# A change to a kernel

A Trainium2 kernel in Tile for eight cores. Each change is traced through the code before it is run; then its result is given, and at the end why.

## The reference

~~~python
import numpy as np
import jax
import jax.numpy as jnp
def _softmax(x, axis=-1):
    return jax.nn.softmax(x, axis=axis)
def _gelu(x):
    return jax.nn.gelu(x, approximate=True)
def _silu(x):
    return jax.nn.silu(x)
def _sigmoid(x):
    return jax.nn.sigmoid(x)
def _layernorm(x, axis=-1, eps=1e-05):
    m = jnp.mean(x, axis=axis, keepdims=True)
    v = jnp.var(x, axis=axis, keepdims=True)
    return (x - m) / jnp.sqrt(v + eps)
def _scatter_add(tgt, idx, src, axis=0):
    return tgt.at[idx].add(src)
def _segment_sum(src, seg, n):
    return jax.ops.segment_sum(src, seg, n)
kernel_name = 'mk_seq_preln_d1_jaxref_r8_125019'
def setup_float32(seed: int=0):
    np.random.seed(seed)
    _w = jnp.asarray
    def _L0_attn_setup():
        import jax, jax.numpy as jnp
        import numpy as np
        B, S, HID = (1, 256, 512)
        NH, NKV = (32, 8)
        HD = HID // NH
        GROUPS = NH // NKV
        ROPE_THETA = 10000.0
        def _rope_cos_sin(seq_len, head_dim, dtype=jnp.float32):
            inv_freq = 1.0 / ROPE_THETA ** (jnp.arange(0, head_dim, 2, dtype=jnp.float32) / head_dim)
            t = jnp.arange(seq_len, dtype=jnp.float32)
            freqs = jnp.outer(t, inv_freq)
            emb = jnp.concatenate([freqs, freqs], axis=-1)
            return (jnp.cos(emb).astype(dtype), jnp.sin(emb).astype(dtype))
        def _rotate_half(x):
            x1, x2 = jnp.split(x, 2, axis=-1)
            return jnp.concatenate([-x2, x1], axis=-1)
        def _apply_rope(x, cos, sin):
            return x * cos[None, None] + _rotate_half(x) * sin[None, None]
        key = jax.random.key(0)
        k1, k2, k3, k4, k5 = jax.random.split(key, 5)
        return {'hidden_states': jax.random.normal(k1, (B, S, HID), jnp.float32), 'Wq': jax.random.normal(k2, (NH * HD, HID), jnp.float32) * 0.02, 'Wk': jax.random.normal(k3, (NKV * HD, HID), jnp.float32) * 0.02, 'Wv': jax.random.normal(k4, (NKV * HD, HID), jnp.float32) * 0.02, 'Wo': jax.random.normal(k5, (HID, NH * HD), jnp.float32) * 0.02}
    _L0_attn_in = _L0_attn_setup()
    def _L0_ffn_setup():
        import jax, jax.numpy as jnp
        import numpy as np
        HIDDEN = 512
        INTER = 1376
        key = jax.random.key(0)
        k0, k1, k2, k3 = jax.random.split(key, 4)
        scale_h = 1.0 / np.sqrt(HIDDEN)
        scale_i = 1.0 / np.sqrt(INTER)
        return {'x': jax.random.normal(k0, (4, 32, HIDDEN), dtype=jnp.float32), 'w_gate': jax.random.normal(k1, (INTER, HIDDEN), dtype=jnp.float32) * scale_h, 'w_up': jax.random.normal(k2, (INTER, HIDDEN), dtype=jnp.float32) * scale_h, 'w_down': jax.random.normal(k3, (HIDDEN, INTER), dtype=jnp.float32) * scale_i}
    _L0_ffn_in = _L0_ffn_setup()
    _d = {'L0_attn_hidden_states': _L0_attn_in['hidden_states'], 'L0_attn_Wq': _L0_attn_in['Wq'], 'L0_attn_Wk': _L0_attn_in['Wk'], 'L0_attn_Wv': _L0_attn_in['Wv'], 'L0_attn_Wo': _L0_attn_in['Wo'], 'L0_ffn_w_gate': _L0_ffn_in['w_gate'], 'L0_ffn_w_up': _L0_ffn_in['w_up'], 'L0_ffn_w_down': _L0_ffn_in['w_down']}
    _x0 = _d['L0_attn_hidden_states']
    _d['L0_attn_hidden_states'] = jax.random.normal(jax.random.fold_in(jax.random.key(0), 1), (2, 1024, 512), dtype=_x0.dtype)
    del _x0
    return _d
def reference_float32(L0_attn_hidden_states, L0_attn_Wq, L0_attn_Wk, L0_attn_Wv, L0_attn_Wo, L0_ffn_w_gate, L0_ffn_w_up, L0_ffn_w_down):
    def _L0_attn_ref(hidden_states, Wq, Wk, Wv, Wo):
        import jax, jax.numpy as jnp
        import numpy as np
        B, S, HID = (1, 256, 512)
        NH, NKV = (32, 8)
        HD = HID // NH
        GROUPS = NH // NKV
        ROPE_THETA = 10000.0
        def _rope_cos_sin(seq_len, head_dim, dtype=jnp.float32):
            inv_freq = 1.0 / ROPE_THETA ** (jnp.arange(0, head_dim, 2, dtype=jnp.float32) / head_dim)
            t = jnp.arange(seq_len, dtype=jnp.float32)
            freqs = jnp.outer(t, inv_freq)
            emb = jnp.concatenate([freqs, freqs], axis=-1)
            return (jnp.cos(emb).astype(dtype), jnp.sin(emb).astype(dtype))
        def _rotate_half(x):
            x1, x2 = jnp.split(x, 2, axis=-1)
            return jnp.concatenate([-x2, x1], axis=-1)
        def _apply_rope(x, cos, sin):
            return x * cos[None, None] + _rotate_half(x) * sin[None, None]
        bsz, q_len, _ = hidden_states.shape
        q = (hidden_states @ Wq.T).reshape(bsz, q_len, NH, HD).transpose(0, 2, 1, 3)
        k = (hidden_states @ Wk.T).reshape(bsz, q_len, NKV, HD).transpose(0, 2, 1, 3)
        v = (hidden_states @ Wv.T).reshape(bsz, q_len, NKV, HD).transpose(0, 2, 1, 3)
        cos, sin = _rope_cos_sin(q_len, HD, hidden_states.dtype)
        q = _apply_rope(q, cos, sin)
        k = _apply_rope(k, cos, sin)
        k = jnp.repeat(k, GROUPS, axis=1)
        v = jnp.repeat(v, GROUPS, axis=1)
        scale = 1.0 / jnp.sqrt(jnp.asarray(HD, hidden_states.dtype))
        logits = jnp.einsum('bhqd,bhkd->bhqk', q, k) * scale
        causal = jnp.tril(jnp.ones((q_len, q_len), dtype=bool))
        logits = jnp.where(causal[None, None], logits, jnp.finfo(logits.dtype).min)
        attn = jax.nn.softmax(logits, axis=-1)
        out = jnp.einsum('bhqk,bhkd->bhqd', attn, v)
        out = out.transpose(0, 2, 1, 3).reshape(bsz, q_len, NH * HD)
        return out @ Wo.T
    def _L0_ffn_ref(x, w_gate, w_up, w_down):
        import jax, jax.numpy as jnp
        import numpy as np
        HIDDEN = 512
        INTER = 1376
        gate = jax.nn.silu(jnp.einsum('bsh,ih->bsi', x, w_gate))
        up = jnp.einsum('bsh,ih->bsi', x, w_up)
        return jnp.einsum('bsi,hi->bsh', gate * up, w_down)
    x = L0_attn_hidden_states
    x = x + _L0_attn_ref(_layernorm(x, axis=-1), L0_attn_Wq, L0_attn_Wk, L0_attn_Wv, L0_attn_Wo)
    x = x + _L0_ffn_ref(_layernorm(x, axis=-1), L0_ffn_w_gate, L0_ffn_w_up, L0_ffn_w_down)
    return x
_drawn_inputs = setup_float32
def setup_float32(seed=0):
    import zlib
    import numpy as np
    out = dict(_drawn_inputs(seed))
    spreads = {}
    factors = {'L0_attn_Wq': 8.0, 'L0_attn_Wk': 8.0, 'L0_attn_Wv': 2.691, 'L0_attn_Wo': 2.788}
    for name, (base, spread) in spreads.items():
        noise = np.random.default_rng([zlib.crc32(name.encode()), seed]).standard_normal(out[name].shape)
        drawn = base * np.exp(spread * noise) if base else spread * noise
        out[name] = jnp.asarray(drawn.astype(out[name].dtype))
    for name, factor in factors.items():
        out[name] = (out[name] * factor).astype(out[name].dtype)
    return out
def setup_inputs():
    return {k: jnp.asarray(v).astype(jnp.bfloat16) for k, v in setup_float32(0).items()}
def reference(**inputs):
    out = reference_float32(**{k: v.astype(jnp.float32) for k, v in inputs.items()})
    return jax.tree.map(lambda v: v.astype(jnp.bfloat16), out)
~~~

## The kernel

This version passes the check below.

~~~python
from contextlib import ExitStack
import numpy as np
import ml_dtypes
from concourse import bass, mybir
from concourse.libnrt import PhysicalAddress, get_dma_mask_from_physical, logical_to_physical_core_id
F32 = mybir.dt.float32
BF = mybir.dt.bfloat16
FP = mybir.dt.float16
I32 = mybir.dt.int32
AF = mybir.ActivationFunctionType
OP = mybir.AluOpType
AX = mybir.AxisListType
NEG = -1.0e9
GUESS = 28.0
THRESH = 0.2495
GROUPS = [list(range(8))]
def input_shard_spec():
    return {"L0_attn_hidden_states": ("core_a", None, None)}
def _tables():
    inv = 1.0 / 10000.0 ** (np.arange(0, 16, 2, dtype=np.float32) / 16.0)
    t = np.arange(1024, dtype=np.float32)
    fr = np.outer(t, inv)
    cos = np.concatenate([np.cos(fr), np.cos(fr)], -1)
    sin = np.concatenate([-np.sin(fr), np.sin(fr)], -1)
    cs = np.stack([cos, sin], 1).astype(np.float16)
    kcs = np.ascontiguousarray(cs.reshape(8, 128, 2, 16).transpose(1, 2, 0, 3))
    qcs = np.ascontiguousarray(cs.reshape(2, 128, 4, 2, 16).transpose(2, 1, 3, 0, 4))
    v = np.arange(32)
    p = np.arange(128)
    L = np.zeros((4, 128, 128), np.float32)
    for i in range(4):
        m = (4 * v[:, None] + i < p[None]) & (p[None] <= 4 * v[:, None] + i + 4)
        L[i] = np.tile(np.where(m, NEG, 0.0), (4, 1))
    R = np.tile(np.where(v[:, None] >= v[None], 1.0, 0.0), (4, 1))
    tt = np.arange(128)
    kk = np.arange(512)
    M = np.stack([np.where(kk[None] <= 4 * tt[:, None] + i, 0.0, NEG) for i in range(4)])
    pos = 4 * tt[None] + np.arange(4)[:, None]
    sh = np.select([pos < 1, pos < 2, pos < 4, pos < 8, pos < 16, pos < 32], [0.0, 6.0, 11.0, 16.0, 20.0, 24.0], GUESS) / 8.0
    G = np.stack([sh, -sh], -1).astype(np.float32)
    bf = ml_dtypes.bfloat16
    return G, kcs, qcs, L.astype(bf), R.astype(bf), M.astype(bf), np.eye(128, dtype=np.float32)
def kernel(tc, ins, outs):
    nc = tc.nc
    x = ins["L0_attn_hidden_states"]
    wq, wk, wv, wo = (ins["L0_attn_W" + s] for s in "qkvo")
    wg, wu, wd = ins["L0_ffn_w_gate"], ins["L0_ffn_w_up"], ins["L0_ffn_w_down"]
    out = outs[0]
    pid = nc.partition_id()
    own = pid % 4
    G_h, kcs_h, qcs_h, L_h, R_h, M_h, eye = _tables()
    dram = lambda a, n: nc.inline_tensor(a, name=n)
    kcs_d, qcs_d = dram(kcs_h, "kcs_d"), dram(qcs_h, "qcs_d")
    G_d = dram(G_h, "G_d")
    L_d, R_d, M_d = dram(L_h, "L_d"), dram(R_h, "R_d"), dram(M_h, "M_d")
    eyef_d = dram(eye.astype(np.float16), "eyef_d")
    eyeb_d = dram(eye.astype(ml_dtypes.bfloat16), "eyeb_d")
    with ExitStack() as es:
        sb = es.enter_context(tc.sbuf_pool(name="sb", bufs=1))
        wk_ = es.enter_context(tc.sbuf_pool(name="wk", bufs=2))
        pp = es.enter_context(tc.sbuf_pool(name="pp", bufs=4))
        sps = es.enter_context(tc.psum_pool(name="sps", bufs=3))
        spo = es.enter_context(tc.psum_pool(name="spo", bufs=1))
        spm = es.enter_context(tc.psum_pool(name="spm", bufs=1))
        def wide(dt=F32):
            return sps.tile([128, 2, 512 if dt == F32 else 1024], dt, name="S", tag="S")
        def bank(shape, dt=F32, big=False):
            if big:
                return sps.tile(shape, dt, name="S", tag="S")
            return spm.tile(shape, dt, name="mp", tag="misc")
        xT = sb.tile([128, 4, 1024], BF, name="xT")
        wkvT = sb.tile([128, 4, 256], BF, name="wkvT")
        wqT = sb.tile([128, 4, 512], BF, name="wqT")
        woT = sb.tile([128, 4, 512], BF, name="woT")
        wgT = sb.tile([128, 4, 1376], BF, name="wgT")
        wuT = sb.tile([128, 4, 1376], BF, name="wuT")
        wdT = sb.tile([128, 11, 512], BF, name="wdT")
        xo = sb.tile([128, 2, 512], BF, name="xo")
        kcs = sb.tile([128, 2, 8, 16], FP, name="kcs")
        qcs = sb.tile([128, 2, 2, 16], FP, name="qcs")
        Lm = sb.tile([128, 128], BF, name="Lm")
        Rm = sb.tile([128, 32], BF, name="Rm")
        Mk = sb.tile([128, 512], BF, name="Mk")
        idf = sb.tile([128, 128], FP, name="idf")
        idb = sb.tile([128, 128], BF, name="idb")
        onesb = sb.tile([128, 128], BF, name="onesb")
        Gs = sb.tile([128, 2, 2], F32, name="Gs")
        mhalf = sb.tile([128, 4], F32, name="mhalf")
        x0 = x[0]
        xor = x0.rearrange("(c t four) h -> t c (four h)", c=2, four=4)[:, :, bass.ds(own * 512, 512)]
        nc.vector.memset(mhalf[:], -0.5)
        nc.vector.memset(Gs[:, 1, 0:1], GUESS / 8.0)
        nc.vector.memset(Gs[:, 1, 1:2], -GUESS / 8.0)
        hot = sb.tile([128, 512], BF, name="hot")
        junk = sb.tile([128, 4], F32, name="junk")
        nc.vector.memset(onesb[:], 1.0 / 512.0)
        nc.vector.memset(hot[:], 0.0)
        nc.sync.dma_start_transpose(wkvT[:, :, 0:128], wk[:, :])
        nc.sync.dma_start_transpose(wqT[:], wq[:, :])
        nc.sync.dma_start_transpose(xT[:, :, 0:512], x0[0:512, :])
        nc.sync.dma_start_transpose(wkvT[:, :, 128:256], wv[:, :])
        nc.sync.dma_start_transpose(xT[:, :, 512:1024], x0[512:1024, :])
        nc.sync.dma_start(Mk[:], M_d.rearrange("i t k -> t i k")[:, bass.ds(own, 1), :])
        nc.sync.dma_start(Lm[:], L_d.rearrange("i t k -> t i k")[:, bass.ds(own, 1), :])
        nc.sync.dma_start(Rm[:], R_d[:])
        nc.sync.dma_start(idb[:], eyeb_d[:])
        nc.sync.dma_start_transpose(woT[:], wo[:, :])
        nc.sync.dma_start_transpose(wgT[:], wg[:, :])
        nc.sync.dma_start_transpose(wuT[:], wu[:, :])
        nc.sync.dma_start_transpose(wdT[:, 0:10, :], wd[:, 0:1280])
        nc.sync.dma_start_transpose(wdT[:, 10:11, :], wd[:, 1248:1376])
        nc.scalar.dma_start(xo[:, 0:1, :], xor[:, 0:1, :])
        nc.gpsimd.dma_start(idf[:], eyef_d[:])
        nc.gpsimd.dma_start(qcs[:], qcs_d.rearrange("i t a c d -> t i (a c d)")[:, bass.ds(own, 1), :])
        nc.gpsimd.dma_start(kcs[:], kcs_d[:])
        nc.gpsimd.dma_start(xo[:, 1:2, :], xor[:, 1:2, :])
        nc.gpsimd.dma_start(Gs[:, 0:1, :], G_d.rearrange("i t k -> t i k")[:, bass.ds(own, 1), :])
        KT = [sb.tile([128, 2, 512], FP, name=f"KT{b}") for b in range(2)]
        V = [sb.tile([128, 4, 8, 32], BF, name=f"V{b}") for b in range(2)]
        ktok = [sb.tile([128, 4, 8, 32], FP, name=f"ktok{b}") for b in range(2)]
        qtok = [sb.tile([128, 32, 32], FP, name=f"qtok{c}") for c in range(2)]
        qsel = [sb.tile([128, 2, 4, 32], FP, name=f"qsel{c}") for c in range(2)]
        for b in range(2):
            nc.vector.memset(qtok[b][:, :, 16:32], 0.0)
            nc.vector.memset(qsel[b][:, :, :, 16:32], 0.0)
            nc.vector.memset(ktok[b][:, :, :, 17:32], 0.0)
            nc.vector.memset(ktok[b][:, :, :, 16:17], 32.0)
            nc.vector.memset(V[b][:, :, :, 17:32], 0.0)
            nc.vector.memset(V[b][:, :, :, 16:17], 1.0)
        class Stats:
            def __init__(self, n, name):
                self.n = n
                self.st = sb.tile([128, n, 6], F32, name=name + "_st")
                self.mv = sb.tile([128, n, 2], F32, name=name + "_mv")
                self.rs = sb.tile([128, n], F32, name=name + "_rs")
            def bn(self, k, src):
                nc.vector.bn_stats(self.st[:, k, :], src)
            def rstd(self):
                for k in range(self.n):
                    nc.vector.bn_aggr(self.mv[:, k, :], self.st[:, k, :])
                nc.vector.tensor_scalar(self.rs[:], self.mv[:, :, 1], 1e-5, None, OP.add)
                nc.gpsimd.tensor_tensor(self.rs[:], self.rs[:], mhalf[:, 0:self.n], OP.pow)
                return self
        wC = sb.tile([128, 4, 256], FP, name="wkvC")
        def centred(a, eng):
            cs = slice(128 * a, 128 * a + 128)
            mp = wide()
            for c in range(4):
                nc.tensor.matmul(mp[:, 0, 0:128], onesb[:], wkvT[:, c, cs], start=c == 0, stop=c == 3)
            yield
            mean = mp[:, 0, 0:128]
            if eng is nc.gpsimd:
                wm = sb.tile([128, 128], F32, name="wm")
                nc.scalar.copy(wm[:], mean)
                mean = wm[:]
                yield
            eng.tensor_tensor(wC[:, :, cs], wkvT[:, :, cs], mean.unsqueeze(1).to_broadcast([128, 4, 128]), OP.subtract)
        def kv_project(b, pv, a, tiles=range(4)):
            cs = slice(128 * a, 128 * a + 128)
            for k in tiles:
                kt = 4 * b + k
                for c in range(4):
                    nc.tensor.matmul(pv[:, k, cs], xT[:, c, kt * 128:(kt + 1) * 128], wC[:, c, cs],
                                     start=c == 0 and k % 2 == 0 and (a == 0 or b == 1), stop=c == 3, skip_group_check=True)
        kraws = [sb.tile([128, 4, 8, 16], FP, name=f"kraw{b}") for b in range(2)]
        kcss = [sb.tile([128, 2, 4, 16], FP, name=f"kcs{b}") for b in range(2)]
        def kv_rope(b, eng, lo, n):
            ks = slice(lo, lo + n)
            kraw = kraws[b]
            t1 = sb.tile([128, n, 8, 16], FP, name=f"kt1{b}{lo}")
            t2 = sb.tile([128, n, 8, 16], FP, name=f"kt2{b}{lo}")
            eng.tensor_tensor(t1[:], kraw[:, ks], kcss[b][:, 0, ks, :].unsqueeze(2).to_broadcast([128, n, 8, 16]), OP.mult)
            for d, s in ((slice(0, 8), slice(8, 16)), (slice(8, 16), slice(0, 8))):
                eng.tensor_tensor(t2[:, :, :, d], kraw[:, ks, :, s], kcss[b][:, 1, ks, d].unsqueeze(2).to_broadcast([128, n, 8, 8]), OP.mult)
            eng.tensor_tensor(ktok[b][:, ks, :, 0:16], t1[:], t2[:], OP.add)
        def k_transpose(b, tp):
            for h in range(2):
                for k in range(4):
                    nc.tensor.transpose(tp[:, h, k, :], ktok[b][:, k, 4 * h:4 * h + 4, :], idf[:])
        sq = [sb.tile([128, 4, 512], BF, name=f"xsq{b}") for b in range(2)]
        krs = [sb.tile([128, 4], F32, name=f"krs{b}") for b in range(2)]
        def square(b, c, eng):
            src = xT[:, c, 512 * b:512 * b + 512]
            if eng is nc.scalar:
                nc.scalar.activation(sq[b][:, c], src, AF.Square)
            else:
                eng.tensor_tensor(sq[b][:, c], src, src, OP.mult)
        def sums(b, a, st):
            for k in range(4):
                for c in range(4):
                    src = sq[b][:, c, k * 128:(k + 1) * 128] if a else xT[:, c, 512 * b + k * 128:512 * b + (k + 1) * 128]
                    nc.tensor.matmul(st[:, b, a, k:k + 1], src, onesb[:, 0:1], start=b == 0 and a == 0 and k == 0 and c == 0, stop=c == 3, skip_group_check=True)
        def krstd(b, st):
            m, rs = sb.tile([128, 4], F32, name=f"km{b}"), krs[b]
            nc.vector.tensor_copy(m[:], st[:, b, 0, :])
            yield
            nc.vector.tensor_tensor(m[:], m[:], m[:], OP.mult)
            yield
            nc.vector.scalar_tensor_tensor(rs[:], st[:, b, 1, :], 1e-5, m[:], OP.add, OP.subtract)
            nc.gpsimd.tensor_tensor(rs[:], rs[:], mhalf[:], OP.pow)
        def kscale(b, eng):
            eng.tensor_tensor(kcss[b][:], kcs[:, :, 4 * b:4 * b + 4, :], krs[b][:].unsqueeze(1).unsqueeze(3).to_broadcast([128, 2, 4, 16]), OP.mult)
        def v_out(b, pv):
            for k in range(4):
                nc.scalar.activation(V[b][:, k, :, 0:16], pv[:, k, 128:256].rearrange("p (g d) -> p g d", d=16), AF.Identity, scale=krs[b][:, k:k + 1])
        wq5 = wqT[:].rearrange("p k (h g j d) -> p k h j g d", h=2, g=4, j=4)
        def transpose4(src, dt, idt, name, eng=None):
            tp = bank([128, 4, 128], dt)
            for k in range(4):
                nc.tensor.transpose(tp[:, k, :], src[:, k * 128:(k + 1) * 128], idt[:])
            t = wk_.tile([128, 4, 128], dt, name=name)
            (eng or nc.vector.tensor_copy)(t[:], tp[:])
            yield
            return t
        def q_norm(c, st):
            xn = wk_.tile([128, 512], FP, name="xn")
            nc.vector.tensor_scalar(xn[:], xo[:, c, :], st.mv[:, 0, 0:1], st.rs[:, 0:1], OP.subtract, OP.mult)
            return xn
        def q_project(c, xnT):
            mp = bank([128, 32, 16], F32, True)
            for h in range(2):
                for k in range(4):
                    nc.tensor.matmul(mp[:, 16 * h:16 * h + 16, :].rearrange("p (j g) d -> p j g d", g=4), xnT[:, k, :], wq5[:, k, h],
                                     start=k == 0 and h == 0, stop=k == 3, skip_group_check=True)
            return mp
        def q_out(c, mp, both=True):
            qraw = wk_.tile([128, 32, 16], FP, name="qraw")
            sq = wk_.tile([128, 32, 16], F32, name="sq")
            nc.scalar.copy(qraw[:], mp[:])
            if both:
                nc.scalar.activation(sq[:], mp[:], AF.Square)
            return qraw, sq
        def q_rope(c, qraw):
            q = qtok[c]
            t1 = wk_.tile([128, 32, 16], FP, name="qo1")
            t2 = wk_.tile([128, 32, 16], FP, name="qo2")
            nc.vector.tensor_tensor(t1[:], qraw[:], qcs[:, 0, c, :].unsqueeze(1).to_broadcast([128, 32, 16]), OP.mult)
            yield
            for d, s in ((slice(0, 8), slice(8, 16)), (slice(8, 16), slice(0, 8))):
                nc.vector.tensor_tensor(t2[:, :, d], qraw[:, :, s], qcs[:, 1, c, d].unsqueeze(1).to_broadcast([128, 32, 8]), OP.mult)
                yield
            nc.vector.tensor_tensor(q[:, :, 0:16], t1[:], t2[:], OP.add)
        def q_back(c, sq):
            q, big = qtok[c], c == 0
            n2 = wk_.tile([128, 32], F32, name="n2")
            top = wk_.tile([128, 1], F32, name="top")
            sel = wk_.tile([128, 32], F32, name="sel")
            qs = wk_.tile([128, 2, 4, 64], FP, name="qs")
            nc.vector.tensor_reduce(n2[:], sq[:], AX.X, OP.add)
            nc.vector.tensor_reduce(top[:], n2[:], AX.X, OP.max)
            yield
            nc.vector.scalar_tensor_tensor(qs[:].rearrange("p h j (g d) -> p (h j g) d", d=16), n2[:].unsqueeze(2).to_broadcast([128, 32, 16]), top[:],
                                           q[:, :, 0:16], OP.is_ge, OP.mult)
            nc.vector.tensor_tensor(qs[:, :, 0:2], qs[:, :, 0:2], qs[:, :, 2:4], OP.add)
            nc.vector.tensor_tensor(qsel[c][:, :, :, 0:16], qs[:, :, 0].rearrange("p h (g d) -> p h g d", d=16),
                                    qs[:, :, 1].rearrange("p h (g d) -> p h g d", d=16), OP.add)
            nc.vector.tensor_scalar(sel[:], n2[:], top[:], None, OP.is_ge)
            yield
            tp = bank([128, 2, 128], FP)
            for h in range(2):
                nc.tensor.transpose(tp[:, h, :], qsel[c][:, h], idf[:])
            pass
            qsT = wk_.tile([128, 2, 128], FP, name="qsT")
            nc.vector.tensor_copy(qsT[:], tp[:])
            yield
            mx = wk_.tile([128, 2], F32, name="smx")
            for kb in range(c + 1):
                if kb:
                    yield
                S = bank([128, 512], F32)
                for h in range(2):
                    nc.tensor.matmul(S[:], qsT[:, h, :], KT[kb][:, h, :], start=h == 0, stop=h == 1)
                if kb == c:
                    tr = wk_.tile([128, 512], BF, name="trash")
                    nc.vector.tensor_tensor_reduce(tr[:], S[:], Mk[:], 1.0, NEG * 4, OP.add, OP.max, mx[:, kb:kb + 1])
                else:
                    nc.vector.tensor_reduce(mx[:, kb:kb + 1], S[:], AX.X, OP.max)
            if c == 1:
                nc.vector.tensor_tensor(mx[:, 0:1], mx[:, 0:1], mx[:, 1:2], OP.max)
            nc.vector.tensor_scalar(mx[:, 0:1], mx[:, 0:1], -1.0 / 32.0, Gs[:, c, 0:1], OP.mult, OP.add)
            nc.vector.tensor_scalar(q[:, :, 16], sel[:], mx[:, 0:1], Gs[:, c, 1:2], OP.mult, OP.add)
            yield
            return (yield from q_transpose(c, False))
        def q_transpose(c, big):
            q = qtok[c]
            QT = wk_.tile([128, 2, 4, 128], FP, name="QT")
            tp = bank([128, 2, 4, 128], FP, big)
            for h in range(2):
                for j in range(4):
                    nc.tensor.transpose(tp[:, h, j, :], q[:, 16 * h + 4 * j:16 * h + 4 * j + 4, :], idf[:])
            for h in range(2):
                nc.vector.tensor_copy(QT[:, h], tp[:, h])
            yield
            return QT
        fl = sb.tile([128, 2, 2, 4, 4], F32, name="fl")
        def flag():
            mn = sb.tile([128, 1], BF, name="flm")
            bad = sb.tile([1, 1], I32, name="flb")
            nc.vector.tensor_reduce(mn[:], fl[:].rearrange("p c h j g -> p (c h j g)"), AX.X, OP.min)
            yield
            mp = bank([1, 1], F32, True)
            nc.tensor.matmul(mp[:], mn[:], onesb[:, 0:1], start=True, stop=True)
            nc.vector.tensor_scalar(bad[:], mp[:], THRESH, None, OP.is_lt)
            yield
            return nc.values_load(bad[0:1, 0:1], min_val=0, max_val=1)
        def true_max(c):
            q = qtok[c]
            nc.vector.memset(q[:, :, 16:17], 0.0)
            QT = run(q_transpose(c, True))
            ml = sb.tile([128, c + 1, 32], F32, name=f"ml{c}")
            for hd in range(32):
                h, j, gg = hd // 16, hd // 4 % 4, hd % 4
                r = slice(32 * gg, 32 * gg + 32)
                for kb in range(c + 1):
                    S = bank([128, 512], F32, True)
                    nc.tensor.matmul(S[:], QT[r, h, j, :], KT[kb][r, h, :], start=True, stop=True, tile_position=(32 * gg, 0), skip_group_check=True)
                    tr = wk_.tile([128, 512], BF, name="trash")
                    if kb == c:
                        nc.vector.tensor_tensor_reduce(tr[:], S[:], Mk[:], 1.0, NEG * 4, OP.add, OP.max, ml[:, kb, hd:hd + 1])
                    else:
                        nc.vector.tensor_reduce(ml[:, kb, hd:hd + 1], S[:], AX.X, OP.max)
            if c == 1:
                nc.vector.tensor_tensor(ml[:, 0, :], ml[:, 0, :], ml[:, 1, :], OP.max)
            nc.vector.tensor_scalar(q[:, :, 16], ml[:, 0, :], -1.0 / 32.0, None, OP.mult)
            return run(q_transpose(c, True))
        class Attention:
            def __init__(self, c, QT, checked=True):
                self.c, self.QT, self.checked = c, QT, checked
                self.A = wk_.tile([128, 32, 16], FP, name="A")
                self.P = {}
                self.rounds = [(h, kt) for h in range(2) for kt in range(4 * c + 4)]
            def W(self, kt):
                return 128 - max(0, 32 * (kt - 4 * self.c))
            def scores(self, h, kt, warm=0):
                W, QT = self.W(kt), self.QT
                diag = kt >= 4 * self.c
                S2 = [wide() for _ in range(2)]
                for _ in range(warm):
                    nc.tensor.matmul(S2[0][:, 0, :], onesb[:], hot[:], start=True, stop=True, skip_group_check=True)
                for m in range(2 if diag else 1):
                    for gg in range(4):
                        r = slice(32 * gg, 32 * gg + 32)
                        Sv = S2[gg // 2][:, gg % 2, 0:4 * W].rearrange("p (j w) -> p j w", w=W)
                        if m == 0:
                            nc.tensor.matmul(Sv, KT[kt // 4][r, h, (kt % 4) * 128:(kt % 4 + 1) * 128], QT[r, h, :, 128 - W:128],
                                             start=True, stop=not diag, tile_position=(32 * gg, 0), skip_group_check=True)
                        else:
                            nc.tensor.matmul(Sv[:, :, 0:32], Lm[r, :], Rm[r, :].unsqueeze(1).to_broadcast([32, 4, 32]),
                                             start=False, stop=True, tile_position=(32 * gg, 0), skip_group_check=True)
                P = pp.tile([128, 4, 512], BF, name="P")
                self.P[h, kt] = P
                for gp in range(2):
                    nc.scalar.activation(P[:, 2 * gp:2 * gp + 2, 0:4 * W], S2[gp][:, :, 0:4 * W], AF.Exp, scale=0.25)
            def values(self, h, kt):
                W = self.W(kt)
                if kt == 0:
                    self.O = spo.tile([128, 4, 128], F32, name="O")
                P = self.P.pop((h, kt))
                last = kt == 4 * self.c + 3
                for gg in range(4):
                    nc.tensor.matmul(self.O[32 * gg:32 * gg + 32, :, 128 - W:128], V[kt // 4][:, kt % 4, 4 * h + gg, :],
                                     P[:, gg, 0:4 * W].rearrange("p (j w) -> p j w", w=W),
                                     start=kt == 0, stop=last, tile_position=(0, 32 * gg), skip_group_check=True)
                if last:
                    self.Os = wk_.tile([128, 4, 128], BF, name="Os")
                    if self.c == 1 and h == 1:
                        nc.scalar.copy(self.Os[:], self.O[:])
                    else:
                        nc.vector.tensor_copy(self.Os[:], self.O[:])
                    return self.normalise(h, self.Os, self.checked)
            def normalise(self, h, Os, checked=True):
                tp = bank([128, 4, 4, 32], BF)
                for j in range(4):
                    nc.tensor.transpose(tp[:, j, :, :], Os[:, j, :], idb[:])
                pass
                rl = wk_.tile([128, 4, 4], F32, name="rl")
                nc.vector.reciprocal(rl[:], tp[:, :, :, 16])
                if checked:
                    t = wk_.tile([128, 4, 4], F32, name="rlc")
                    nc.gpsimd.tensor_scalar(t[:], rl[:], 1.0e26, None, OP.is_le)
                    nc.gpsimd.tensor_scalar(fl[:, self.c, h], rl[:], 1.0e-30, None, OP.is_ge)
                    nc.gpsimd.tensor_tensor(fl[:, self.c, h], fl[:, self.c, h], t[:], OP.mult)
                nc.vector.tensor_tensor(self.A[:, 16 * h:16 * h + 16, :].rearrange("p (g j) d -> p j g d", j=4),
                                        tp[:, :, :, 0:16], rl[:].unsqueeze(3).to_broadcast([128, 4, 4, 16]), OP.mult)
                yield
        ys = [Stats(1, f"sy{c}") for c in range(2)]
        def rest(c, A, yo, tail):
            y = sb.tile([128, 512], F32, name=f"y{c}")
            yn = sb.tile([128, 512], FP, name=f"yn{c}")
            yield from rest_a(c, A, y, yn, tail)
            yield
            if not tail:
                yield
            yield from rest_b(c, y, yn, yo, tail)
        def rest_a(c, A, y, yn, tail):
            AT = yield from transpose4(A[:].rearrange("p h d -> p (h d)"), FP, idf, "AT")
            mp = bank([128, 512], F32, tail)
            if tail:
                nc.tensor.matmul(mp[:], idb[:], xo[:, c, :], start=True, stop=False)
            for k in range(4):
                nc.tensor.matmul(mp[:], AT[:, k, :], woT[:, k, :], start=k == 0 and not tail, stop=k == 3)
            st = ys[c]
            if tail:
                yield
                st.bn(0, mp[:])
                nc.scalar.copy(y[:], mp[:])
                st.rstd()
                yield
            else:
                nc.vector.tensor_tensor(y[:], mp[:], xo[:, c, :], OP.add)
                st.bn(0, y[:])
            if not tail:
                st.rstd()
            mv, rs = st.mv, st.rs
            nc.vector.tensor_scalar(yn[:], y[:], mv[:, 0, 0:1], rs[:, 0:1], OP.subtract, OP.mult)
            yield
        def rest_b(c, y, yn, yo, tail):
            ynT = yield from transpose4(yn, FP, idf, "ynT", nc.scalar.copy if tail else None)
            hT = wk_.tile([128, 11, 128], BF, name="hT")
            if not tail:
                nc.vector.memset(wdT[0:32, 10, :], 0.0)
            def gate_up(t0, n):
                busy[0] = True
                if tail:
                    S = wide()
                    gp, up = (S[:, i, 0:n * 128].rearrange("p (m t) -> p m t", t=128) for i in range(2))
                else:
                    S = bank([128, 4, 128])
                    gp, up = S[:, 0:n], S[:, 2:2 + n]
                for w, ps in ((wgT, gp), (wuT, up)):
                    for m in range(n):
                        s = 1248 if t0 + m == 10 else (t0 + m) * 128
                        for k in range(4):
                            nc.tensor.matmul(ps[:, m, :], w[:, k, s:s + 128], ynT[:, k, :],
                                             start=k == 0 and m == 0 and (tail or w is wgT), stop=k == 3, skip_group_check=True)
                return n, gp, up
            def act(t0, n, gp, up):
                th = wk_.tile([128, 4, 128], BF, name="th")
                nc.scalar.activation(th[:, 0:n, :], gp, AF.Tanh, scale=0.5 if tail else 1.0)
                if tail:
                    a = wk_.tile([128, 4, 128], BF, name="sgb")
                    u = wk_.tile([128, 4, 128], BF, name="sgu")
                    nc.scalar.activation(u[:, 0:n, :], up, AF.Copy, scale=0.5)
                    nc.vector.scalar_tensor_tensor(a[:, 0:n, :], th[:, 0:n, :], 1.0, gp, OP.add, OP.mult)
                    nc.vector.tensor_tensor(hT[:, t0:t0 + n, :], a[:, 0:n, :], u[:, 0:n, :], OP.mult)
                else:
                    a = wk_.tile([128, 4, 128], BF, name="sgb")
                    nc.vector.scalar_tensor_tensor(a[:, 0:n, :], th[:, 0:n, :], 1.0, gp, OP.add, OP.mult)
                    nc.vector.tensor_tensor(hT[:, t0:t0 + n, :], a[:, 0:n, :], up, OP.mult)
            if tail:
                parts = [(t0, gate_up(t0, n)) for t0, n in ((0, 4), (4, 4), (8, 2), (10, 1))]
                for t0, p in parts:
                    act(t0, *p)
                for h in range(2):
                    mp = bank([128, 256], F32, h == 1)
                    hs = slice(256 * h, 256 * h + 256)
                    for m in range(11):
                        nc.tensor.matmul(mp[:], hT[:, m, :], wdT[:, m, hs], start=m == 0, stop=m == 10)
                    nc.vector.tensor_tensor(yo[c][:, hs], mp[:], y[:, hs], OP.add)
                    yield
                return
            else:
                last = None
                for t0 in range(0, 11, 2):
                    n, gp, up = gate_up(t0, min(2, 11 - t0))
                    gu = wk_.tile([128, 2, 2, 128], BF, name="gu")
                    nc.vector.tensor_scalar(gu[:, 0, 0:n], gp, 0.5, None, OP.mult)
                    nc.vector.tensor_copy(gu[:, 1, 0:n], up)
                    if last:
                        act(*last)
                    last = (t0, n, gu[:, 0, 0:n], gu[:, 1, 0:n])
                    yield
                act(*last)
                yield
            mp = bank([128, 512], F32, True)
            for m in range(11):
                nc.tensor.matmul(mp[:], hT[:, m, :], wdT[:, m, :], start=m == 0, stop=m == 10)
                if m in (3, 6, 8, 10):
                    yield
            nc.vector.tensor_tensor(yo[c][:], mp[:], y[:], OP.add)
        yo = [sb.tile([128, 512], BF, name=f"yo{c}") for c in range(2)]
        rc = [sb.tile([128, 8, 512], BF, name=f"rc{c}") for c in range(2)]
        def send(cc, c, hs, k):
            dv = out.rearrange("b (c t i) h -> c t b i h", c=2, i=4)[c]
            for arm in tc.SwitchCoreId([mybir.EngineType.Pool, mybir.EngineType.SP], n=128):
                base = arm.logical - arm.logical % 8
                me = arm.logical % 8
                phys = [logical_to_physical_core_id(base + r, 0, trn_type="TRN2") for r in range(8)]
                masks = [get_dma_mask_from_physical(phys[r], phys[0]) for r in range(8)]
                if me:
                    pa = PhysicalAddress.from_phys(phys[0])
                    cc.remote_dma(rc[c][:, me, hs], yo[c][:, hs], remote_sem=cc.sems[k], pid=pa.pnc, routing_id=pa.rid, dma_engine_mask=masks[me])
                else:
                    cc.wait_entry_barrier(synchronizes=[rc[c][:, :, hs]])
                    nc.sync.dma_start(out=dv[:, 0, 0, hs], in_=yo[c][:, hs])
                    cc.wait_inc(cc.sems[k], sum(bin(masks[r]).count("1") for r in range(1, 8)), acquire=[rc[c][:, :, hs]])
                    nc.sync.dma_start(out=dv[:, 0, 1:4, hs], in_=rc[c][:, 1:4, hs])
                    nc.sync.dma_start(out=dv[:, 1, :, hs], in_=rc[c][:, 4:8, hs])
        def run(g):
            while True:
                try:
                    next(g)
                except StopIteration as e:
                    return e.value
        class Filler:
            def __init__(self):
                self.q, self.out, self.urgent, self.held = [], {}, [], None
            def add(self, key, g):
                self.q.append((key, g))
            def step(self):
                if not self.q and not self.urgent:
                    return False
                if self.urgent and not self.held:
                    self.q.insert(0, (None, self.urgent.pop(0)))
                key, g = self.q[0]
                try:
                    self.held = next(g)
                except StopIteration as e:
                    self.out[key] = e.value
                    self.q.pop(0)
                    self.held = None
                return True
            def drain(self):
                while self.step():
                    pass
        ENG = {mybir.EngineType.PE, mybir.EngineType.Activation, mybir.EngineType.DVE, mybir.EngineType.Pool}
        def heat(n, big=False):
            warm = bank([128, 512], F32, True) if big else spo.tile([128, 512], F32, name="O")
            for _ in range(n):
                nc.tensor.matmul(warm[:], onesb[:], hot[:], start=True, stop=True, skip_group_check=True)
        sx0, sx1 = Stats(1, "sx0"), Stats(1, "sx1")
        def side1(qb):
            next(qb)
            yield
            next(qb)
            yield
            tp = bank([128, 2, 4, 128], FP)
            k_transpose(1, tp)
            nc.vector.tensor_copy(KT[1][:], tp[:].rearrange("p h k t -> p h (k t)"))
            yield
            return (yield from qb)
        es.enter_context(tc.manual_schedule(engines=ENG))
        if True:
            heat(8)
            nc.scalar.activation(junk[:], mhalf[:], AF.Exp)
            sx0.bn(0, xo[:, 0, :])
            sx0.rstd()
            w = centred(0, nc.vector)
            next(w)
            run(w)
            xn0 = q_norm(0, sx0)
            heat(2)
            xnT0 = run(transpose4(xn0, FP, idf, "xnT"))
            heat(1)
            mp0 = q_project(0, xnT0)
            sx1.bn(0, xo[:, 1, :])
            sx1.rstd()
            qraw0, sq0 = q_out(0, mp0)
            xn1 = q_norm(1, sx1)
            for c in range(3):
                square(0, c, nc.vector)
            square(0, 3, nc.scalar)
            heat(2)
            pv0 = wide()[:].rearrange("p a (b n) -> p (a b) n", n=256)
            kv_project(0, pv0, 0)
            nc.scalar.copy(kraws[0][:].rearrange("p k g d -> p k (g d)"), pv0[:, :, 0:128])
            st = spo.tile([128, 2, 2, 4], F32, name="O")
            sums(0, 0, st)
            sums(0, 1, st)
            w = centred(1, nc.gpsimd)
            next(w)
            tp1 = bank([128, 4, 128], FP)
            for k in range(4):
                nc.tensor.transpose(tp1[:, k, :], xn1[:, k * 128:(k + 1) * 128], idf[:])
            wm = next(w)
            xnT1 = wk_.tile([128, 4, 128], FP, name="xnT")
            nc.scalar.copy(xnT1[:], tp1[:])
            qr, ks = q_rope(0, qraw0), krstd(0, st)
            next(qr)
            next(ks)
            next(qr)
            next(ks)
            next(qr)
            run(ks)
            run(qr)
            run(w)
            pv1 = wide()[:].rearrange("p a (b n) -> p (a b) n", n=256)
            kv_project(1, pv1, 0)
            sums(1, 0, st)
            mp1 = q_project(1, xnT1)
            for c in range(4):
                square(1, c, nc.scalar)
            nc.scalar.copy(kraws[1][:].rearrange("p k g d -> p k (g d)"), pv1[:, :, 0:128])
            qb = q_back(0, sq0)
            next(qb)
            kscale(0, nc.vector)
            kv_rope(0, nc.vector, 0, 4)
            next(qb)
            qraw1, sq1 = q_out(1, mp1, False)
            tp = sps.tile([128, 2, 4, 128], FP, name="S", tag="S")
            k_transpose(0, tp)
            nc.scalar.copy(KT[0][:, 0], tp[:, 0].rearrange("p k t -> p (k t)"))
            nc.vector.tensor_copy(KT[0][:, 1], tp[:, 1].rearrange("p k t -> p (k t)"))
            nc.scalar.activation(sq1[:], mp1[:], AF.Square)
            kv_project(0, pv0, 1, (0, 1))
            next(qb)
            kv_project(0, pv0, 1, (2, 3))
            v_out(0, pv0)
            qr = q_rope(1, qraw1)
            next(qr)
            next(qr)
            next(qb)
            sums(1, 1, st)
            pv1 = wide()[:].rearrange("p a (b n) -> p (a b) n", n=256)
            kv_project(1, pv1, 1)
            ks = krstd(1, st)
            next(ks)
            next(qr)
            next(ks)
            run(ks)
            kscale(1, nc.gpsimd)
            kv_rope(1, nc.gpsimd, 0, 4)
            run(qr)
            QT0 = run(qb)
            v_out(1, pv1)
            qb1 = q_back(1, sq1)
            next(qb1)
            next(qb1)
        fill = Filler()
        busy = [False]
        lag = []
        def values():
            att, h, kt = lag.pop(0)
            return att.values(h, kt)
        def attend(att, fill):
            for h, kt in att.rounds:
                att.scores(h, kt, 0 if busy[0] else 2 if att.c else 1)
                busy[0] = False
                lag.append((att, h, kt))
                g = values() if len(lag) > 2 else None
                fill.step()
                if g is not None:
                    fill.urgent.append(g)
        att0 = Attention(0, QT0)
        fill.add("QT1", side1(qb1))
        attend(att0, fill)
        while "QT1" not in fill.out:
            fill.step()
        with ExitStack() as es2:
            if True:
                nc.vector.memset(rc[0][0:1, 0, 0:1], 0.0)
                cc = es2.enter_context(tc.collective(replica_groups=GROUPS, shared_outs=[rc[0][:], rc[1][:]], sems=3))
                att1 = Attention(1, fill.out["QT1"])
                def side0():
                    yield
                    yield
                    yield from rest(0, att0.A, yo, False)
                fill.add("r0", side0())
                attend(att1, fill)
                while lag:
                    g1 = values()
                heat(1, True)
                fill.step()
                run(g1)
                fill.step()
                y = sb.tile([128, 512], F32, name="y1")
                yn = sb.tile([128, 512], FP, name="yn1")
                ra = rest_a(1, att1.A, y, yn, True)
                ld = flag()
                next(ld)
                next(ra)
                tc.mark_branch_hint_location("slow", hint="LikelyTaken")
                next(ld)
                fill.step()
                next(ra)
                fill.step()
                bad = run(ld)
                heat(8, True)
                next(ra)
                fill.drain()
                run(ra)
                with tc.If(bad, preferred_fallthrough_block=True, label="slow"):
                    for c in range(2):
                        att = Attention(c, true_max(c), False)
                        for rd in att.rounds:
                            att.scores(*rd)
                            g = att.values(*rd)
                            if g is not None:
                                run(g)
                        if c == 0:
                            run(rest(0, att.A, yo, False))
                        else:
                            run(rest_a(1, att.A, y, yn, False))
                rb = rest_b(1, y, yn, yo, True)
                next(rb)
                send(cc, 0, slice(0, 512), 0)
                next(rb)
                send(cc, 1, slice(0, 256), 1)
                run(rb)
                send(cc, 1, slice(256, 512), 2)
~~~

## The check

Each version is built for the chip and then run in the instruction-level simulator with its race detector on. The run must end, and the outputs must be finite and agree with the reference within bounds. A version can fail by a data race, a semaphore race, a deadlock, NaN or inf, wrong values, a read of memory that it has not written, or a refusal by the build. The simulator fills memory that was never written with NaN and refuses most reads of bytes that still belong to an earlier tile. Tile gives a tile its slot at its first write; tiles of one tag take their slots in the order in which the code first writes them, while other ready work may be reordered; a deadlock over slots is found when the kernel is built. The race detector takes semaphore waits and drains, with what follows from them, as order. Queue order serves between TensorE's matmuls and transposes, except in the row-tile case below; on another engine it does not order a compute instruction's write after an earlier compute instruction's read, whatever the distance. It also counts as data races, when nothing orders them, two engines on one PSUM bank and 32-partition quadrant, reads included; two matmuls from different row tiles of one tiling mode into one bank and quadrant; and two Pool instructions in which different Q7 cores both read or both write the same 16 partitions, the cores being counted from each operand's start partition. A wait on an engine's compute instruction covers its earlier compute instructions. Most reads of SBUF or PSUM bytes last written under another tensor's name are refused, padding included.

## Change 1, to the kernel above

~~~diff
--- before.py
+++ after.py
@@ -201,6 +201,10 @@
         def kscale(b, eng):
             eng.tensor_tensor(kcss[b][:], kcs[:, :, 4 * b:4 * b + 4, :], krs[b][:].unsqueeze(1).unsqueeze(3).to_broadcast([128, 2, 4, 16]), OP.mult)
         def v_out(b, pv):
+            if b:
+                rb = krs[b][:].unsqueeze(2).unsqueeze(3).to_broadcast([128, 4, 8, 16])
+                nc.vector.tensor_tensor(V[b][:, :, :, 0:16], pv[:, :, 128:256].rearrange("p k (g d) -> p k g d", d=16), rb, OP.mult)
+                return
             for k in range(4):
                 nc.scalar.activation(V[b][:, k, :, 0:16], pv[:, k, 128:256].rearrange("p (g d) -> p g d", d=16), AF.Identity, scale=krs[b][:, k:k + 1])
         wq5 = wqT[:].rearrange("p k (h g j d) -> p k h j g d", h=2, g=4, j=4)
@@ -331,26 +335,26 @@
                 self.rounds = [(h, kt) for h in range(2) for kt in range(4 * c + 4)]
             def W(self, kt):
                 return 128 - max(0, 32 * (kt - 4 * self.c))
-            def scores(self, h, kt, warm=0):
+            def scores(self, h, kt, gp, warm=0):
                 W, QT = self.W(kt), self.QT
                 diag = kt >= 4 * self.c
-                S2 = [wide() for _ in range(2)]
+                S = wide()
                 for _ in range(warm):
-                    nc.tensor.matmul(S2[0][:, 0, :], onesb[:], hot[:], start=True, stop=True, skip_group_check=True)
+                    nc.tensor.matmul(S[:, 0, :], onesb[:], hot[:], start=True, stop=True, skip_group_check=True)
                 for m in range(2 if diag else 1):
-                    for gg in range(4):
+                    for a in range(2):
+                        gg = 2 * gp + a
                         r = slice(32 * gg, 32 * gg + 32)
-                        Sv = S2[gg // 2][:, gg % 2, 0:4 * W].rearrange("p (j w) -> p j w", w=W)
+                        Sv = S[:, a, 0:4 * W].rearrange("p (j w) -> p j w", w=W)
                         if m == 0:
                             nc.tensor.matmul(Sv, KT[kt // 4][r, h, (kt % 4) * 128:(kt % 4 + 1) * 128], QT[r, h, :, 128 - W:128],
                                              start=True, stop=not diag, tile_position=(32 * gg, 0), skip_group_check=True)
                         else:
                             nc.tensor.matmul(Sv[:, :, 0:32], Lm[r, :], Rm[r, :].unsqueeze(1).to_broadcast([32, 4, 32]),
                                              start=False, stop=True, tile_position=(32 * gg, 0), skip_group_check=True)
-                P = pp.tile([128, 4, 512], BF, name="P")
-                self.P[h, kt] = P
-                for gp in range(2):
-                    nc.scalar.activation(P[:, 2 * gp:2 * gp + 2, 0:4 * W], S2[gp][:, :, 0:4 * W], AF.Exp, scale=0.25)
+                if gp == 0:
+                    self.P[h, kt] = pp.tile([128, 4, 512], BF, name="P")
+                nc.scalar.activation(self.P[h, kt][:, 2 * gp:2 * gp + 2, 0:4 * W], S[:, :, 0:4 * W], AF.Exp, scale=0.25)
             def values(self, h, kt):
                 W = self.W(kt)
                 if kt == 0:
@@ -383,6 +387,7 @@
                 nc.vector.tensor_tensor(self.A[:, 16 * h:16 * h + 16, :].rearrange("p (g j) d -> p j g d", j=4),
                                         tp[:, :, :, 0:16], rl[:].unsqueeze(3).to_broadcast([128, 4, 4, 16]), OP.mult)
                 yield
+        down_next = [False]
         ys = [Stats(1, f"sy{c}") for c in range(2)]
         def rest(c, A, yo, tail):
             y = sb.tile([128, 512], F32, name=f"y{c}")
@@ -472,10 +477,12 @@
                     yield
                 act(*last)
                 yield
+                down_next[0] = True
+                yield
             mp = bank([128, 512], F32, True)
             for m in range(11):
                 nc.tensor.matmul(mp[:], hT[:, m, :], wdT[:, m, :], start=m == 0, stop=m == 10)
-                if m in (3, 6, 8, 10):
+                if m in (2, 5, 10):
                     yield
             nc.vector.tensor_tensor(yo[c][:], mp[:], y[:], OP.add)
         yo = [sb.tile([128, 512], BF, name=f"yo{c}") for c in range(2)]
@@ -628,38 +635,39 @@
             next(qb1)
         fill = Filler()
         busy = [False]
-        lag = []
-        def values():
-            att, h, kt = lag.pop(0)
-            return att.values(h, kt)
-        def attend(att, fill):
-            for h, kt in att.rounds:
-                att.scores(h, kt, 0 if busy[0] else 2 if att.c else 1)
-                busy[0] = False
-                lag.append((att, h, kt))
-                g = values() if len(lag) > 2 else None
-                fill.step()
-                if g is not None:
-                    fill.urgent.append(g)
         att0 = Attention(0, QT0)
         fill.add("QT1", side1(qb1))
-        attend(att0, fill)
-        while "QT1" not in fill.out:
-            fill.step()
         with ExitStack() as es2:
             if True:
-                nc.vector.memset(rc[0][0:1, 0, 0:1], 0.0)
-                cc = es2.enter_context(tc.collective(replica_groups=GROUPS, shared_outs=[rc[0][:], rc[1][:]], sems=3))
-                att1 = Attention(1, fill.out["QT1"])
                 def side0():
                     yield
-                    yield
                     yield from rest(0, att0.A, yo, False)
-                fill.add("r0", side0())
-                attend(att1, fill)
-                while lag:
-                    g1 = values()
-                heat(1, True)
+                att, att1, done = att0, None, None
+                att0.scores(*att0.rounds[0], 0)
+                for n in range(8 + 16):
+                    rd = att.rounds[n % 8 if n < 8 else n - 8]
+                    att.scores(*rd, 1, 0 if busy[0] or n < 8 else 1)
+                    busy[0] = False
+                    this = (att, rd)
+                    if n == 7:
+                        while "QT1" not in fill.out:
+                            fill.step()
+                        nc.vector.memset(rc[0][0:1, 0, 0:1], 0.0)
+                        cc = es2.enter_context(tc.collective(replica_groups=GROUPS, shared_outs=[rc[0][:], rc[1][:]], sems=3))
+                        att = att1 = Attention(1, fill.out["QT1"])
+                        fill.add("r0", side0())
+                    if n < 23:
+                        att.scores(*att.rounds[n + 1 if n < 7 else n - 7], 0, 0 if n < 7 else 1)
+                    g = done[0].values(*done[1]) if done else None
+                    done = this
+                    if n < 23:
+                        fill.step()
+                    if g is not None:
+                        fill.urgent.append(g)
+                g1 = att1.values(*done[1])
+                heat(2, True)
+                while not down_next[0]:
+                    fill.step()
                 fill.step()
                 run(g1)
                 fill.step()
@@ -675,15 +683,16 @@
                 next(ra)
                 fill.step()
                 bad = run(ld)
-                heat(8, True)
                 next(ra)
                 fill.drain()
+                heat(10, True)
                 run(ra)
                 with tc.If(bad, preferred_fallthrough_block=True, label="slow"):
                     for c in range(2):
                         att = Attention(c, true_max(c), False)
                         for rd in att.rounds:
-                            att.scores(*rd)
+                            for gp in range(2):
+                                att.scores(*rd, gp)
                             g = att.values(*rd)
                             if g is not None:
                                 run(g)
~~~

### Trace

1. The hunks in order.
 - `v_out`: for `b == 1`, one VectorE `tensor_tensor` replaces four ScalarE activations. It reads `pv` (PSUM tag S) and `krs[1]`, and writes `V[1][..., 0:16]`.
 - `scores`: takes `gp`, uses one `wide()` tile and two row groups per call. P is made at `gp == 0`.
 - `down_next`: a Python flag, set in `rest_b` when not tail, with one extra `yield`.
 - Down projection: its yields move to m in (2, 5, 10).
 - Main loop: `attend` and `lag` give way to 24 trips. Scores for the next round's `gp` 0 go before values of the previous round, and `side0` loses one of its two yields.
 - `heat(2, True)`, `while not down_next[0]`, and `heat(10, True)` after `fill.drain()`.
 - Slow path: calls `scores` for both `gp`.

2. `v_out`. `rb` is `krs[1]` [128,4] unsqueezed to [128,4,1,1] and broadcast to [128,4,8,16]. `pv[:, :, 128:256]` rearranges to [128,4,8,16], the same shape as the output. The Trainium skill's PSUM page says a VectorE instruction may take at most one tensor input from PSUM; here only `pv` is there, and `krs` is SBUF. `krs[1]` is written in `run(ks)` before `v_out(1, pv1)`. Column 16 of V keeps its memset. Nothing is wrong here.

3. `scores`. At `gp` 0, a = 0, 1 gives gg = 0, 1; at `gp` 1, gg = 2, 3. `Sv` uses bank a of the tile, so two row groups go to two different banks. The diagonal term follows in the same bank from the same row group. Do warm matmuls share a bank with row tile 32*gg? They write bank 0 as a full-array matmul, as the earlier code did in `S2[0][:, 0, :]`; the score matmul then has `start=True` and overwrites. P at `gp` 0 gets columns 0:2, at `gp` 1 columns 2:4, from the dictionary entry of the same key. The difference closes.

4. Pool slots. Tag S has three two-bank slots. Each score tile is read by one Exp and is then free; no tile stays half used between calls. P has four slots: after the `gp` 0 call for round n+1, P of rounds n-1, n and n+1 are live, three of four. No cycle over slots arises from this order.

5. Loop indices. n = 0: `rd = rounds[0]`, `gp` 1, then rounds[1] `gp` 0; `done` is None. n = 6: rounds[6], then rounds[7]. n = 7: `rd = rounds[7]`, `this = (att0, rd7)` before `att` is rebound, then `att1.rounds[0]` `gp` 0. n = 8: `att1.rounds[0]` `gp` 1, then rounds[1]. n = 23: rounds[15], and no next. Every round gets both halves, each before its `values`. `g1` is round 15's generator. The indices hold.

6. When does the normalise of each att0 head half run? `values` at trip n handles round n-1. Round 3 (h = 0, last) is handled at n = 4. Its generator is not started there; the line `fill.urgent.append(g)` stands after `fill.step()`. At n = 5 `step` inserts it and runs the body, which writes `A[:, 0:16, :]`. At n = 6 it ends and is popped.

7. QT1 steps. `qb1` was advanced twice earlier. `side1` gives yields at: the third `qb` yield, the kb = 1 yield, after the KT[1] copy, the yield after `q[:, :, 16]`, the yield of `q_transpose`, then the return. That is six steps: five at n = 0..4, the sixth in the `while "QT1"` loop at n = 7. At n = 7 the queue is therefore empty when `fill.add("r0", side0())` runs, and `urgent` is empty too.

8. Does r0 begin before A is complete? At n = 7, after the add, `g` is None (round 6 is not last), and `fill.step()` runs r0 to its only leading `yield`. At n = 8 `done` is `(att0, rd7)`, with rd7 = (1, 3), so `values` issues the last O matmuls and the Os copy and returns the unstarted normalise for h = 1. The next line in that trip is `fill.step()`, before `fill.urgent.append(g)`. `urgent` is empty, so the step resumes r0.

9. That resume enters `rest(0, att0.A, ...)`, then `rest_a`, then `transpose4(A[:].rearrange("p h d -> p (h d)"), ...)`. Four transposes over columns 0:512 of A are issued at once. Columns 256:512 are heads 16:32, whose sole writer is `self.A[:, 16 * h:16 * h + 16, :]` with h = 1 in the generator just returned. That body is traced only at n = 9. No memset covers A.

10. Could the dependency tracking repair this? It orders a read after writes already traced; here the write comes later in the code, so it can only be held behind the read. PE and DVE are also in manual schedule, in code order. The earlier code had two leading yields: one step at round 6's values, one at round 7's, and the third step took the urgent normalise first. The new loop has the same two steps between the add and the append (n = 7 and n = 8), but one yield. The suspicion stands, on every schedule.

11. Which bytes are read? `att0.A` is the first tile of tag A and got its slot at the h = 0 write. Its upper half has had no writer, so the transposes at k = 2 and 3 read unwritten fp16, NaN-filled in the simulator. AT, y, and `yo[0]` would all inherit NaN.

12. Remaining places. `down_next` is set inside r0 before the down projection and never cleared, so the `while` ends. `heat(10, True)` takes tag S after `next(ra)` has emitted the readers of `mp`; its tile has no readers and frees. The slow path makes both halves before `values`. These close.

13. Weighing: one certain fault, the read of `A[:, 16:32]` at n = 8 before any write. It precedes any output, so a refusal or report of the unwritten read is expected first; NaN in the result is the other face of the same fault. The forecast is a read of never-written memory.

Verdict before the run: it reads memory that it has not written, or goes out of bounds (chance of passing: 4 in 100).

### Result

The version produced NaN or inf.

~~~text
concourse.bass_interp.WorkerFailure: Worker process crashed during simulation: 1 (exit code 1), 2 (exit code 1), 3 (exit code 1), 4 (exit code 1), 5 (exit code 1), 6 (exit code 1), 7 (exit code 1), 8 (exit code 1)
Worker 1 raised bass_rust.NonfiniteError: mp_756 has 32768 nan elements, 50%
(The other workers' errors are in this exception's `raised`, and on stderr.)
~~~

## Trying a fix

Steps 8 to 11 found this fault. The message's `mp_756` fits `transpose4`'s [128, 4, 128] tile: 32768 NaN of 65536 elements, 50%, are slices k = 2 and 3, from the unwritten upper half of `A`. The repair must resume `r0` only after that normalise; one more leading `yield` does so.

~~~diff
--- before.py
+++ after.py
@@ -642,4 +642,5 @@
                 def side0():
                     yield
+                    yield
                     yield from rest(0, att0.A, yo, False)
                 att, att1, done = att0, None, None
~~~

Steps at n = 7 and 8 now stop at the two leading yields. At n = 9 the urgent normalise writes the upper half, at n = 10 it ends, and at n = 11 `r0` reads all of `A`. Later steps shift by one, but `while not down_next[0]` absorbs that, so the down projection starts at the same place with one tag S slot held. The main risk left is a race or slot fault that the NaN hid. Chance of passing: 88 in 100.

The patched version passed the check.

The pass confirms that the NaN came from `rest` starting before the h = 1 normalise. The patch cures the fault: the Filler now emits the write before the transposes. It takes back the removal of the second leading `yield`, so `r0` enters `rest` at n = 11 instead of n = 8. By the code, `fill.urgent.append(g)` before `fill.step()` would also mend it, untested. The patched version was not run on a chip, and no run tested the other hunks alone.

## Why change 1 failed

The rule that decides: a dependency orders a read only behind writes already emitted. It follows from how accesses are tracked, in the order in which the code emits them. The kernel before the change had the same step-before-append order; its second `yield` spent the step that came with round 7's values, so the urgent normalise went next.

On a chip (not run) harm follows from the code too: the transposes would take whatever bytes stood in A, and the later write never reaches `yo[0]`, so the output would be wrong.

The trace in hindsight. The forecast named the right fault, but its verdict named the wrong class: it expected an unwritten read to be reported, and the run reported NaN or inf. Step 8 decided it, with steps 9 and 10. Recounting the filler confirms them: five QT1 steps at n = 0..4, the h = 0 normalise at n = 5 and 6, the sixth QT1 step at n = 7.

Step 13 is false in one phrase: "a refusal or report of the unwritten read is expected first". The simulator let the read pass and reported NaN in the transposes' output, which the step named as the other face of the fault. The patched version passed, so no second fault lay behind it in the check.

To carry over. When a change alters how many steps a generator waits, or when its work is queued, recount the steps up to each read and check that every write whose bytes it needs has been emitted by then, not merely created or appended to a queue.
